# Earlier first-part slot counting in the tile loop, and a reordered VectorE stretch between event search and pair maps

A Trainium2 kernel in raw Bass, reviewed for correctness before it was run.

## The reference

~~~python
import numpy as np
import jax
import jax.numpy as jnp
def _softmax(x, axis=-1):
    return jax.nn.softmax(x, axis=axis)
def _gelu(x):
    return jax.nn.gelu(x, approximate=True)
def _silu(x):
    return jax.nn.silu(x)
def _sigmoid(x):
    return jax.nn.sigmoid(x)
def _layernorm(x, axis=-1, eps=1e-05):
    m = jnp.mean(x, axis=axis, keepdims=True)
    v = jnp.var(x, axis=axis, keepdims=True)
    return (x - m) / jnp.sqrt(v + eps)
def _scatter_add(tgt, idx, src, axis=0):
    return tgt.at[idx].add(src)
def _segment_sum(src, seg, n):
    return jax.ops.segment_sum(src, seg, n)
kernel_name = 'mk_adaln_ffn_d1_seqx_r4_637a3e'
def setup_inputs(seed: int=0):
    np.random.seed(seed)
    _w = jnp.asarray
    def _rec_inputs():
        import jax
        import jax.numpy as jnp
        _rk = jax.random.key(seed)
        x = -0.000125 + 0.9999 * jax.random.normal(jax.random.fold_in(_rk, 1), (32, 64, 256), jnp.float32)
        _lenS = 64 - jax.random.randint(jax.random.fold_in(_rk, 7), (32,), 0, max(1, 64 // 4) + 1, jnp.int32)
        _lenS2 = 64 - jax.random.randint(jax.random.fold_in(_rk, 8), (32,), 0, max(1, 64 // 4) + 1, jnp.int32)
        cond_1024 = jax.random.uniform(jax.random.fold_in(_rk, 11), (32, 256), jnp.float32, 0.0, 0.999927)
        return (x, cond_1024)
    x, cond_1024 = _rec_inputs()
    def _L0_cond_setup():
        import jax, jax.numpy as jnp
        import numpy as np
        DT = 0.001
        key = jax.random.key(seed)
        k1, k2 = jax.random.split(key)
        inputs = jax.random.normal(k1, (16, 512, 256), dtype=jnp.float32)
        initial_state = jax.random.uniform(k2, (16, 256), dtype=jnp.float32)
        return {'inputs': inputs, 'initial_state': initial_state}
    _L0_cond_all = _L0_cond_setup()
    _L0_cond_in = {k: v for k, v in _L0_cond_all.items() if k in ()}
    del _L0_cond_all
    def _L0_ffn_setup():
        import jax, jax.numpy as jnp
        import numpy as np
        HID, FFN, E, K = (256, 1024, 8, 2)
        CAP_FACTOR = 1.25
        key = jax.random.key(seed)
        k1, k2, k3, k4 = jax.random.split(key, 4)
        B, T = (4, 512)
        x = jax.random.normal(k1, (B, T, HID), dtype=jnp.float32)
        router_w = jax.random.normal(k2, (E, HID), dtype=jnp.float32) * 0.02
        w1 = jax.random.normal(k3, (E, HID, FFN), dtype=jnp.float32) * 0.02
        w2 = jax.random.normal(k4, (E, FFN, HID), dtype=jnp.float32) * 0.02
        return {'x': x, 'router_w': router_w, 'w1': w1, 'w2': w2}
    _L0_ffn_all = _L0_ffn_setup()
    _L0_ffn_in = {k: v for k, v in _L0_ffn_all.items() if k in ('router_w', 'w1', 'w2')}
    del _L0_ffn_all
    return {'x': x, 'cond_1024': cond_1024, 'L0_ffn_router_w': _L0_ffn_in['router_w'], 'L0_ffn_w1': _L0_ffn_in['w1'], 'L0_ffn_w2': _L0_ffn_in['w2']}
def reference(x, cond_1024, L0_ffn_router_w, L0_ffn_w1, L0_ffn_w2):
    import jax
    import jax.numpy as jnp
    def _L0_cond_ref(inputs, initial_state):
        import jax, jax.numpy as jnp
        import numpy as np
        DT = 0.001
        rates = jax.nn.relu(inputs) * DT
        c = initial_state[:, None, :] + jnp.cumsum(rates, axis=1)
        fl = jnp.floor(c)
        prev = jnp.concatenate([jnp.floor(initial_state)[:, None, :], fl[:, :-1, :]], axis=1)
        spikes = fl - prev
        return spikes / DT
    def _L0_ffn_ref(x, router_w, w1, w2):
        import jax, jax.numpy as jnp
        import numpy as np
        HID, FFN, E, K = (256, 1024, 8, 2)
        CAP_FACTOR = 1.25
        B, T, H = x.shape
        N = B * T
        x_flat = x.reshape(N, H)
        C = max(1, int(CAP_FACTOR * N / E * K))
        logits = x_flat @ router_w.T
        probs = jax.nn.softmax(logits, axis=-1)
        top_v, top_i = jax.lax.top_k(probs, K)
        top_v = top_v / jnp.sum(top_v, axis=-1, keepdims=True)
        out = jnp.zeros_like(x_flat)
        for k in range(K):
            eid = top_i[:, k]
            gate = top_v[:, k]
            onehot = jax.nn.one_hot(eid, E, dtype=jnp.int32)
            pos = jnp.take_along_axis(jnp.cumsum(onehot, axis=0), eid[:, None], axis=1)[:, 0] - 1
            keep = pos < C
            slot = jnp.where(keep, eid * C + pos, E * C)
            buf = jnp.zeros((E * C + 1, H), dtype=x.dtype).at[slot].add(x_flat * keep[:, None].astype(x.dtype))
            expert_in = buf[:E * C].reshape(E, C, H)
            h = jax.nn.gelu(jnp.einsum('ech,ehf->ecf', expert_in, w1), approximate=False)
            y = jnp.einsum('ecf,efh->ech', h, w2)
            tok = y.reshape(E * C, H)[jnp.minimum(slot, E * C - 1)]
            out = out + tok * (gate * keep.astype(x.dtype))[:, None]
        return out.reshape(B, T, H)
    x = x + _L0_ffn_ref(_L0_cond_ref(x, cond_1024), L0_ffn_router_w, L0_ffn_w1, L0_ffn_w2)
    return x
_drawn_inputs = setup_inputs
def setup_inputs(seed=0):
    import zlib
    import numpy as np
    out = dict(_drawn_inputs(seed))
    spreads = {}
    factors = {}
    for name, (base, spread) in spreads.items():
        noise = np.random.default_rng([zlib.crc32(name.encode()), seed]).standard_normal(out[name].shape)
        drawn = base * np.exp(spread * noise) if base else spread * noise
        out[name] = jnp.asarray(drawn.astype(out[name].dtype))
    for name, factor in factors.items():
        out[name] = (out[name] * factor).astype(out[name].dtype)
    return out
~~~

## The kernel before

This version passed the check below.

Parts that the change does not touch are left out, as marked.

~~~python
from contextlib import ExitStack
import concourse.bass as bass
import numpy as np
from concourse import mybir
F32 = mybir.dt.float32
F32R = mybir.dt.float32r
BF16 = mybir.dt.bfloat16
I32 = mybir.dt.int32
U32 = mybir.dt.uint32
ALU = mybir.AluOpType
ACT = mybir.ActivationFunctionType
AX_X = mybir.AxisListType.X
P = 128
DT = np.float32(0.001)
SPIKE = float(np.float32(1.0) / DT)
TOP_K = 2
CAP_FACTOR = 1.25
HALF_ULP = 2.0 ** -25
RUN_MAX = 0.49
FAR = 4096.0
def adaln_ffn_kernel(nc, x, cond, router_w, w1, w2, out):
    B, T, H = x.shape
    E, _, FFN = w1.shape
    N = B * T
    TILES = N // P
    BPT = P // T
    KC = H // P
    FC = FFN // P
    CAP = max(1, int(CAP_FACTOR * N / E * TOP_K))
    ST = 2
    SLOTS = ST * P
    PAIRS = P
    EVENTS = P
    JM = 8
    D = E // 2
    INFO = PAIRS + JM + 2
    X_MAX = RUN_MAX / (T * float(DT)) - 0.05
    PARTS = ((0, 10), (10, TILES))
    WARM_START = 8
    WARM = (3, 3, 1)
    POOL_TILES = 1
    XG = TILES // 2
    GW = 2 * H
# ... lines 44 to 47 left out
    with ExitStack() as ctx:
        def sb(name, shape, dt=F32):
            return ctx.enter_context(nc.sbuf_tensor(name, shape, dt))
        def psum(name, shape, dt=F32):
            return ctx.enter_context(nc.psum_tensor(name, shape, dt))
        def sem(name):
            return ctx.enter_context(nc.semaphore(name))
# ... lines 55 to 84 left out
        RING = 4
        rate = sb("rate", [P, RING, 2, H])
        theta_tok = sb("theta_tok", [P, TILES, H])
        XW = H + 4
# ... lines 89 to 98 left out
        slot_info = sb("slot_info", [P, ST, 3])
        chan = sb("chan", [P, ST, JM])
        chan_hit = sb("chan_hit", [P, ST, JM])
        hits = sb("hits", [P, ST])
# ... lines 103 to 126 left out
        PI = 4
# ... lines 128 to 140 left out
        WR = 4
# ... lines 142 to 159 left out
        NV = 1 + 1 + ST + 1 + 2 * ST * E
# ... lines 161 to 186 left out
        GQ = 4
        NQ = TILES // GQ
        V = 28
# ... lines 190 to 203 left out
        small_in = sem("small_in")
        x_in = [sem(f"x_in{i}") for i in range(XG)]
        w2_in = [sem(f"w2_in{i}") for i in range(E)]
        copied = sem("copied")
        vec = sem("vec")
        theta_set = sem("theta_set")
        thetas = sem("thetas")
# ... lines 211 to 285 left out
        CUM = [bank[i] for i in range(3)]
        DIF = [bank[3 + i] for i in range(3)]
        TH = [bank[6 + i] for i in range(2)]
# ... lines 289 to 291 left out
        info_ps = bank[6][:, 32:32 + ST * 3].rearrange("p (t i) -> p t i", t=ST)
        keyed_ps = [bank[2 + t][:, 0:H] for t in range(ST)]
        logit_s = bank[4][:, 0:ST * E].rearrange("p (t e) -> p t e", t=ST)
        rank_ps_s = bank[5][:, 0:ST * 2 * E].rearrange("p (t e) -> p t e", t=ST)
# ... lines 296 to 298 left out
        MAP = [bank[i][:, 0:INFO] for i in (0, 1, 6, 7)]
        OUT = [bank[t][:, 0:H] for t in range(ST)]
        HID = [[bank[2], bank[3]], [bank[4], bank[5]]]
        Y = [bank[6][:, 0:H], bank[7][:, 0:H]]
        CH = FC // 2
# ... lines 304 to 311 left out
        def _(sp):
            sp.dma_start(cond3[:, :], cond.unsqueeze(0).to_broadcast([3, B, H])).then_inc(small_in, 16)
            for g in range(XG):
                sp.dma_start(x_sb[:, 2 * g:2 * g + 2, :], x_tiles[:, 2 * g:2 * g + 2, :]).then_inc(x_in[g], 16)
            for e in range(E):
# ... lines 317 to 319 left out
                if e == 1:
                    for g in range(XG):
                        sp.wait_ge(x_in[g], 16)
                    sp.dma_start(out_tiles, x_sb[:, :, :]).then_inc(copied, 16)
# ... lines 324 to 400 left out
                pool.wait_ge(w2_hi_set, e + 1)
                if e >= 2:
                    pool.wait_ge(y_ready, e - 1)
                g.tensor_tensor(w2_lo[:, e % 2, :, :], w2_sb[:, e % WR, :, :], w2_hi[:, e % 3, :, :],
                                ALU.subtract).then_inc(w2_lo_set[e], 1)
            def map_pairs(e):
                for t in range(ST):
                    ins = g.tensor_scalar(slot_map[:, t, e, 0:PAIRS], slot1[:, 0:PAIRS], pair_at[:, t, e:e + 1],
                                          None, ALU.is_equal)
                ins.then_inc(pairs_mapped, 1)
            def gather(d):
                pool.wait_ge(indexed, d + 1)
                g.indirect_dma_start(
                    out=w1_got[:, d, :], out_offset=None, in_=w1_rows[:, :],
                    in_offset=bass.IndirectOffsetOnAxis(ap=w1_index[:, d:d + 1], axis=0),
                    bounds_check=E * H - 1, oob_is_err=False, compute_op=ALU.bypass).then_inc(w1_in[d], 16)
            split_w2(0)
            pool.wait_ge(pair_at_set, 1)
            for e in range(1, 4):
                map_pairs(e)
            gather(0)
            map_pairs(4)
            map_pairs(5)
            gather(1)
            map_pairs(6)
            map_pairs(7)
            gather(2)
            gather(3)
            split_w2(3)
            split_w2(5)
            pool.wait_ge(copied, 16)
            for t in range(ST):
                pool.wait_ge(out_set, t + 1)
                g.indirect_dma_start(
                    out=out_rows[:, :], out_offset=bass.IndirectOffsetOnAxis(ap=out_index[:, t:t + 1], axis=0),
                    in_=ffn_out[:, t, :], in_offset=None, bounds_check=N - 1, oob_is_err=False,
                    compute_op=ALU.add).then_inc(added, 16)
            pool.wait_ge(added, 16 * ST)
        MASKS = 30
        @block.tensor
        def _(pe):
            def keep_warm(n):
                for _ in range(n):
                    nc.tensor.matmul(bank[2][:, 0:4 * P], ones_b[:, :],
                                     ones_b[:, :].unsqueeze(1).to_broadcast([P, 4, P]), start=True, stop=True)
            def spread_theta(g):
                if g >= 2:
                    pe.wait_ge(theta_out, g - 1)
                for i in range(2):
                    j = 2 * g + i
                    mm = nc.tensor.matmul(TH[g % 2][:, i * H:(i + 1) * H],
                                          spread[:, BPT * j:BPT * (j + 1), :].rearrange("k b t -> k (b t)"),
                                          theta3[:, :], start=True, stop=True)
                mm.then_inc(thetas, 1)
            def cumulate(g):
                pe.wait_ge(rates, g + 1)
                if g >= 3:
                    pe.wait_ge(floored, g - 2)
                nc.tensor.matmul(CUM[g % 3][:, 0:GW], cum_seq[:, :],
                                 rate[:, g % RING, :, :].rearrange("p j c -> p (j c)"),
                                 start=True, stop=True).then_inc(cums, 1)
            def difference(g):
                pe.wait_ge(floored, g + 1)
                if g == 2:
                    pe.wait_ge(router_out, 1)
                if g >= 3:
                    pe.wait_ge(counted, 2 * (g - 2))
                nc.tensor.matmul(DIF[g % 3][:, 0:GW], step_seq[:, :],
                                 floors[:, g % RING, :, :].rearrange("p j c -> p (j c)"),
                                 start=True, stop=True).then_inc(diffs, 1)
            def count_active(part):
                lo, hi = PARTS[part]
                pe.wait_ge(act_set, part + 1)
                pe.wait_ge(masks, MASKS)
                if part == 0:
                    pe.wait_ge(theta_out, XG)
                nc.tensor.matmul(within_ps[:, lo:hi], cum_tile[:, :], active[:, lo:hi], start=True, stop=True)
                nc.tensor.matmul(total_ps_s[:, lo:hi], ones_b[:, :], active[:, lo:hi], start=True, stop=True).then_inc(prefixed, 1)
            pe.wait_ge(ones_set, 1)
            keep_warm(WARM_START)
            pe.wait_ge(few_in, 16)
            pe.wait_ge(masks, 6)
            for k in range(KC):
                mm = nc.tensor.transpose(bank[5][:, k * E:(k + 1) * E], router_rows[:, k * P:(k + 1) * P], ident[0:E, 0:E])
            mm.then_inc(router_t, 1)
            keep_warm(4)
            pe.wait_ge(theta_set, 1)
            spread_theta(0)
            spread_theta(1)
            for g in range(XG):
                cumulate(g)
                if g + 2 < XG:
                    spread_theta(g + 2)
                if g:
                    difference(g - 1)
            count_active(0)
            difference(XG - 1)
            def compact_tile(j):
                if j < TILES - POOL_TILES:
                    pe.wait_ge(slotted, j + 1)
                else:
                    pe.wait_ge(slotted2, j + 1 - (TILES - POOL_TILES))
                for k in range(KC):
                    mm = nc.tensor.matmul(slotsT_ps[k], spikes[:, j, k * P:(k + 1) * P], to_slot[:, j, :],
                                          start=(j == 0), stop=(j == TILES - 1))
                return mm
            for j in range(4):
                compact_tile(j)
            count_active(1)
            for j in range(4, TILES):
                mm = compact_tile(j)
            mm.then_inc(compactT, 1)
            pe.wait_ge(router3_set, 1)
            pe.wait_ge(info_set, len(PARTS))
            def take_info(t):
                for j in range(TILES):
                    mm = nc.tensor.matmul(info_ps[:, t, :], to_slot[:, j, t * P:(t + 1) * P], spikes[:, j, H:H + 3],
                                          start=(j == 0), stop=(j == TILES - 1))
                mm.then_inc(informed, 1)
            take_info(0)
            pe.wait_ge(spikesT_out, 1)
            pe.wait_ge(spikesT_out2, 1)
            for t in range(ST):
                for i, k in ((i, k) for i in range(3) for k in range(KC)):
                    mm = nc.tensor.matmul(logit_s[:, t, :], spikesT[:, k, t * P:(t + 1) * P], router3[:, i, k, :],
                                          start=(i == 0 and k == 0), stop=(i == 2 and k == KC - 1))
            mm.then_inc(logits, 1)
            take_info(1)
            for t in range(ST):
                for k in range(KC):
                    mm = nc.tensor.matmul(keyed_ps[t][:, k * P:(k + 1) * P], spikesT[:, k, t * P:(t + 1) * P],
                                          key_diag[:, k, :], start=True, stop=True)
            mm.then_inc(keyed_mm, 1)
            def count_slots(dst, src):
                for t in range(ST):
                    mm = nc.tensor.matmul(dst[:, t, :], cum_tile[:, :], src[:, t, :], start=True, stop=(t == 0))
                    for before_t in range(t):
                        mm = nc.tensor.matmul(dst[:, t, :], ones_b[:, :], src[:, before_t, :],
                                              start=False, stop=(before_t == t - 1))
                return mm
            pe.wait_ge(chose, TOP_K)
            count_slots(rank_ps_s, chosen).then_inc(ranked, 1)
            nc.tensor.matmul(place_ps[:, 0, :], ones_b[:, :], zeros_b[:, :], start=True, stop=False)
            pe.wait_ge(routes, 1)
            for t in range(ST):
                if t:
                    nc.tensor.matmul(place_ps[:, t, :], ones_b[:, :], routed[:, 0, :], start=True, stop=False)
                for u in range(ST):
                    nc.tensor.matmul(place_ps[:, t, 1::2], ones_b[:, :], routed[:, u, 0::2],
                                     start=False, stop=False, skip_group_check=True)
                mm = nc.tensor.matmul(place_ps[:, t, :], cum_tile[:, :], routed[:, t, :], start=False, stop=True)
            mm.then_inc(placed, 1)
            def make_map(d):
                n = 0
                for e in (2 * d, 2 * d + 1):
                    pe.wait_ge(maps_set, e + 1)
                    if e:
                        pe.wait_ge(pairs_mapped, e)
                    for edge in (from_start, from_end):
                        for t in range(ST):
                            mm = nc.tensor.matmul(MAP[d], edge[:, t, e, :], slot_map[:, t, e, :],
                                                  start=(n == 0), stop=(n == 4 * ST - 1))
                            n += 1
                mm.then_inc(mapped, 1)
            def take_pairs():
                pe.wait_ge(info_set2, 1)
                for e in range(E):
                    for t in range(ST):
                        mm = nc.tensor.matmul(pair_ps[:, e, :], slot_map[:, t, e, 0:PAIRS], pair_info[:, t, :, e],
                                              start=(t == 0), stop=(t == ST - 1))
                mm.then_inc(pair_mm, 1)
            def hidden(d):
                pe.wait_ge(w1_in[d], 16)
                pe.wait_ge(map_out, d + 1)
                for half in range(2):
                    if d >= 2:
                        pe.wait_ge(h_done, 4 * (d - 2) + 2 + half + 1)
                    for i in range(CH):
                        f = half * CH + i
                        mm = nc.tensor.matmul(HID[d % 2][half][:, i * PAIRS:(i + 1) * PAIRS],
                                              w1_got[:, d, f * P:(f + 1) * P], ev_pair[:, d, :], start=True, stop=True)
                    mm.then_inc(h_ready, 1)
            def project(e):
                d = e // 2
                if e >= 2:
                    pe.wait_ge(y_set, e - 1)
# ... lines 587 to 682 left out
        def _(act):
# ... lines 684 to 687 left out
            def take_spikes(g):
                act.wait_ge(diffs, g + 1)
                for i in range(2):
                    j = 2 * g + i
                    nc.scalar.activation(spikes[:, j, 0:H], DIF[g % 3][:, i * H:(i + 1) * H], ACT.Copy,
                                         accum_out=count[:, j:j + 1]).then_inc(counted, 1)
            for g in range(XG):
                take_theta(g)
                if g >= 3:
                    take_spikes(g - 3)
            for g in range(XG - 3, XG):
                take_spikes(g)
            act.wait_ge(warm_set, 1)
# ... lines 701 to 746 left out
            act.wait_ge(verdict_set, 1)
            with act.If(act.value_load(verdict[0:1, 0:1]) != P * NV):
                act.sem_inc(h_act, 1)
                with act.Fori(0, TILES) as j:
                    act.wait_ge(g_max, j + 1)
                    nc.scalar.activation(g_e[:, :], logit, ACT.Exp, bias=g_one[:, 1:2]).then_inc(g_exps, 1)
                with act.Fori(0, E * NQ) as step:
                    for f in range(FC):
                        act.wait_ge(h_mm, step * FC + f + 1)
                        if f == 0:
                            act.wait_ge(y_mm, step + 1)
                        nc.scalar.activation(g_h[:, f, :], bank[f % 2][:, 0:GQ * P], ACT.Gelu).then_inc(h_act, 1)
        @block.vector
        def _(dve):
            v = nc.vector
            steps = [0]
            def link(ins):
                steps[0] += 1
                ins.then_inc(vec, 1)
                dve.wait_ge(vec, steps[0])
            def loose(ins):
                steps[0] += 1
                ins.then_inc(vec, 1)
            v.memset(warm[:, 0:1], 0.0).then_inc(warm_set, 1)
            loose(v.memset(carry_f[:, :], 1.0))
            dve.wait_ge(masks, 3)
            loose(v.tensor_copy(spread[:, :, :], ident3[:, :].unsqueeze(2).to_broadcast([3 * B, B, T])))
            dve.wait_ge(small_in, 16)
            link(v.tensor_scalar(theta[:, :], cond3[:, :], -1.0, 1.0, ALU.mult, ALU.add))
            link(v.tensor_scalar(theta[:, :], theta[:, :], -HALF_ULP, None, ALU.add))
            link(v.tensor_copy(theta_hi[:, :], theta[:, :]))
            link(v.tensor_tensor(theta_r[:, :], theta[:, :], theta_hi[:, :], ALU.subtract))
            link(v.tensor_copy(theta_mid[:, :], theta_r[:, :]))
            loose(v.tensor_copy(theta3[0:B, :], theta_hi[0:B, :]))
            loose(v.tensor_copy(theta3[B:2 * B, :], theta_mid[B:2 * B, :]))
            v.tensor_tensor(theta3[2 * B:, :], theta_r[2 * B:, :], theta_mid[2 * B:, :], ALU.subtract).then_inc(theta_set, 1)
            def take_rates(g):
                dve.wait_ge(x_in[g], 16)
                v.tensor_scalar(rate[:, g % RING, :, :], x_sb[:, 2 * g:2 * g + 2, :], 0.0, float(DT),
                                ALU.max, ALU.mult).then_inc(rates, 1)
            def mark_active(part):
                lo, hi = PARTS[part]
                dve.wait_ge(counted, hi)
                v.tensor_scalar(active[:, lo:hi], count[:, lo:hi], 0.5, None, ALU.is_gt).then_inc(act_set, 1)
                v.tensor_copy(spikes[:, lo:hi, H + 2], count[:, lo:hi]).then_inc(info_set, 1)
            def take_slots(part, maps=()):
                lo, hi = PARTS[part]
                dve.wait_ge(act_set, part + 1)
                dve.wait_ge(masks, MASKS)
                dve.wait_ge(prefixed, part + 1)
                loose(v.tensor_tensor_scan(before[:, lo + 1:hi + 1], carry[:, lo:hi], total_ps_s[:, lo:hi],
                                           before[:, lo:lo + 1] if part else 0.0, ALU.mult, ALU.add))
                for j in maps[0:1]:
                    map_slots(j)
                dve.wait_ge(vec, steps[0])
                loose(v.tensor_tensor(rank_t[:, lo:hi], within_ps[:, lo:hi], before[:, lo:hi], ALU.add))
                for j in maps[1:2]:
                    map_slots(j)
                dve.wait_ge(vec, steps[0])
                v.tensor_tensor(slot_of[:, lo:hi], rank_t[:, lo:hi], active[:, lo:hi], ALU.mult).then_inc(slots_set, 1)
                for j in maps[2:3]:
                    map_slots(j)
                dve.wait_ge(slots_set, part + 1)
            def map_slots(j):
                v.tensor_scalar(to_slot[:, j, :], slot1[:, :], slot_of[:, j:j + 1], None, ALU.is_equal).then_inc(slotted, 1)
            take_rates(0)
            take_rates(1)
            dve.wait_ge(router_t, 1)
            v.tensor_copy(routerT[:, :, :], bank[5][:, 0:KC * E].rearrange("p (k e) -> p k e", k=KC)).then_inc(router_out, 1)
            for g in range(XG):
                dve.wait_ge(cums, g + 1)
                dve.wait_ge(theta_out, g + 1)
                if g >= RING:
                    dve.wait_ge(diffs, g - RING + 1)
                v.tensor_tensor(floors[:, g % RING, :, :].rearrange("p j c -> p (j c)"), CUM[g % 3][:, 0:GW],
                                theta_tok[:, 2 * g:2 * g + 2, :].rearrange("p j c -> p (j c)"), ALU.is_ge).then_inc(floored, 1)
                if g + 2 < XG:
                    take_rates(g + 2)
                dve.wait_ge(vec, steps[0])
                if g == 0:
                    dve.wait_ge(router_out, 1)
                    loose(v.tensor_scalar(router_s[:, :, :], routerT[:, :, :], SPIKE, None, ALU.mult))
                if g == 1:
                    loose(v.tensor_copy(router3[:, 0, :, :], router_s[:, :, :]))
                if g == 2:
                    loose(v.tensor_tensor(router_r[:, :, :], router_s[:, :, :], router3[:, 0, :, :], ALU.subtract))
                if g == 3:
                    loose(v.tensor_copy(router3[:, 1, :, :], router_r[:, :, :]))
                if g == 4:
                    v.tensor_tensor(router3[:, 2, :, :], router_r[:, :, :], router3[:, 1, :, :], ALU.subtract).then_inc(router3_set, 1)
                if g == XG - 2:
                    mark_active(0)
            take_slots(0)
            for j in range(4):
                map_slots(j)
            mark_active(1)
            for j in range(4, 7):
                map_slots(j)
            take_slots(1, maps=(7, 8, 9))
            for j in range(10, TILES - POOL_TILES):
                map_slots(j)
            loose(v.tensor_scalar(unused[:, :], slot_no[:, :], before[:, TILES:TILES + 1], FAR, ALU.is_ge, ALU.mult))
            dve.wait_ge(compactT, 1)
            v.tensor_copy(spikesT[:, 1, :], slotsT_ps[1]).then_inc(spikesT_out2, 1)
            dve.wait_ge(logits, 1)
            link(v.tensor_reduce(top_l[:, :], logit_s, AX_X, ALU.max))
            v.tensor_tensor(shifted[:, :, :], logit_s, top_l[:, :].unsqueeze(2).to_broadcast([P, ST, E]),
                            ALU.subtract).then_inc(shift_set, 1)
            dve.wait_ge(informed, ST)
            loose(v.tensor_copy(slot_info[:, :, :], info_ps))
            dve.wait_ge(exps, 1)
            for t in range(ST):
                loose(v.max(best[:, t, :], expo[:, t, :]))
            dve.wait_ge(vec, steps[0] - ST)
            loose(v.scalar_tensor_tensor(token_no[:, :], slot_info[:, :, 1], float(P), slot_info[:, :, 0], ALU.mult, ALU.add))
            dve.wait_ge(vec, steps[0] - 1)
            for t in range(ST):
                loose(v.max_index(best_at[:, t, :], best[:, t, :], expo[:, t, :]))
            dve.wait_ge(vec, steps[0] - ST)
            loose(v.tensor_tensor(inactive[:, :], token_no[:, :], slot_no[:, :], ALU.subtract))
            dve.wait_ge(vec, steps[0] - 1)
            for k in range(TOP_K):
                v.tensor_tensor(chosen[:, :, k * E:(k + 1) * E], eight[:, :].unsqueeze(1).to_broadcast([P, ST, E]),
                                best_at[:, :, k].unsqueeze(2).to_broadcast([P, ST, E]), ALU.is_equal).then_inc(chose, 1)
            dve.wait_ge(vec, steps[0])
            for t in range(ST):
                loose(v.tensor_scalar(base[:, t, :], first_two[:, :], inactive[:, t:t + 1], unused[:, t:t + 1], ALU.mult, ALU.add))
            dve.wait_ge(chose, TOP_K)
            dve.wait_ge(ranked, 1)
            dve.wait_ge(vec, steps[0])
            link(v.tensor_tensor(rank_s[:, :, :], rank_ps_s, base[:, :, :], ALU.add))
            link(v.scalar_tensor_tensor(kept[:, :, :], rank_s[:, :, :], float(CAP), chosen[:, :, :], ALU.is_le, ALU.mult))
            link(v.tensor_tensor(routed[:, :, 0:E], kept[:, :, 0:E], kept[:, :, E:2 * E], ALU.add))
            v.tensor_tensor(routed[:, :, E:2 * E], routed[:, :, 0:E],
                            slot_info[:, :, 2].unsqueeze(2).to_broadcast([P, ST, E]), ALU.mult).then_inc(routes, 1)
            dve.wait_ge(keyed_mm, 1)
            loose(v.max(chan[:, 0, :], keyed_ps[0]))
            dve.wait_ge(routes, 1)
            dve.wait_ge(placed, 1)
            v.tensor_tensor(pair_at[:, :, :], place_ps[:, :, 0:E], routed[:, :, 0:E], ALU.mult).then_inc(pair_at_set, 1)
            loose(v.tensor_tensor(ev_start[:, :, :], place_ps[:, :, E:2 * E], routed[:, :, E:2 * E], ALU.subtract))
            loose(v.tensor_copy(places[:, :, :], place_ps))
            loose(v.max(chan[:, 1, :], keyed_ps[1]))
            dve.wait_ge(vec, steps[0])
            for t in range(ST):
                loose(v.tensor_copy(slot_map[:, t, :, PAIRS:PAIRS + JM], chan[:, t, :].unsqueeze(1).to_broadcast([P, E, JM])))
            loose(v.tensor_copy(slot_map[:, :, :, PAIRS + JM], ev_start[:, :, :]))
            def make_maps(e):
                for t in range(ST):
                    v.tensor_scalar(from_start[:, t, e, :], place[:, :], ev_start[:, t, e:e + 1], None, ALU.is_ge)
                    ins = v.tensor_scalar(from_end[:, t, e, :], place[:, :], places[:, t, E + e:E + e + 1], -1.0, ALU.is_ge, ALU.mult)
                    if e == 0:
                        ins = v.tensor_scalar(slot_map[:, t, e, 0:PAIRS], slot1[:, 0:PAIRS], pair_at[:, t, e:e + 1], None, ALU.is_equal)
                ins.then_inc(maps_set, 1)
            def make_indices(d):
                one = lambda tile: tile[:, d:d + 1]
                dve.wait_ge(mapped, d + 1)
                link(v.tensor_scalar(one(nth), MAP[d][:, PAIRS + JM:PAIRS + JM + 1], -1.0, part[:, 0:1], ALU.mult, ALU.add))
                loose(v.tensor_scalar(one(ev_base), MAP[d][:, INFO - 1:INFO], 2 * d * H - 1 + FAR, None, ALU.add))
                v.scalar_tensor_tensor(nth_chan[:, d, :], eight[:, :], one(nth), MAP[d][:, PAIRS:PAIRS + JM],
                                       ALU.is_equal, ALU.mult, accum_out=one(ev_chan)).then_inc(info_out, 1)
                dve.wait_ge(info_out, d + 1)
                dve.wait_ge(vec, steps[0])
                v.tensor_scalar(one(w1_index), one(ev_chan), one(ev_base), 0.0, ALU.add, ALU.max).then_inc(indexed, 1)
            def split_w2(e):
                dve.wait_ge(w2_hi_set, e + 1)
                if e >= 2:
                    dve.wait_ge(y_ready, e - 1)
                v.tensor_tensor(w2_lo[:, e % 2, :, :], w2_sb[:, e % WR, :, :], w2_hi[:, e % 3, :, :],
                                ALU.subtract).then_inc(w2_lo_set[e], 1)
            def split_h(d):
                for half in range(2):
                    dve.wait_ge(h_done, 4 * d + 2 + half + 1)
                    at = (slice(None), d % 2, slice(half * CH, (half + 1) * CH), slice(None))
                    v.tensor_tensor(hT_lo[at], hT[at], hT_hi[at], ALU.subtract).then_inc(h_lo_set, 1)
            def take_y(e):
                d = e // 2
                dve.wait_ge(y_ready, e + 1)
                if e % 2 == 0:
                    v.tensor_scalar(y_even[:, d % 2, :], Y[0], pair_gate[:, e:e + 1], None, ALU.mult).then_inc(y_set, 1)
                else:
                    dve.wait_ge(y_set, e)
                    v.scalar_tensor_tensor(y[:, d % 2, :], Y[1], pair_gate[:, e:e + 1], y_even[:, d % 2, :],
                                           ALU.mult, ALU.add).then_inc(y_set, 1)
            def split_y(d):
                if d >= 2:
                    dve.wait_ge(combined, ST * (d - 1))
                v.scalar_tensor_tensor(y_hi[:, d % 2, :], Y[1], pair_gate[:, 2 * d + 1:2 * d + 2], y_even[:, d % 2, :],
                                       ALU.mult, ALU.add).then_inc(y_hi_set, 1)
                dve.wait_ge(y_hi_set, d + 1)
                dve.wait_ge(y_set, 2 * d + 2)
                v.tensor_tensor(y_lo[:, d % 2, :], y[:, d % 2, :], y_hi[:, d % 2, :], ALU.subtract).then_inc(y_lo_set, 1)
            make_maps(0)
            make_maps(1)
            make_maps(2)
            loose(v.tensor_tensor(out_index[:, :], token_no[:, :], unused[:, :], ALU.add))
            loose(v.tensor_tensor(top_sum[:, :], best[:, :, 0], best[:, :, 1], ALU.add))
            make_indices(0)
            loose(v.reciprocal(top_inv[:, :], top_sum[:, :]))
            make_maps(3)
            make_maps(4)
            dve.wait_ge(vec, steps[0])
            loose(v.tensor_tensor(gate1[:, :], best[:, :, 0], top_inv[:, :], ALU.mult))
            loose(v.tensor_tensor(gate2[:, :], best[:, :, 1], top_inv[:, :], ALU.mult))
            make_indices(1)
            make_maps(5)
            make_maps(6)
            for k, (dst, gate) in enumerate(((gates_a, gate1), (gates_b, gate2))):
                loose(v.tensor_tensor(dst[:, :, :], kept[:, :, k * E:(k + 1) * E],
                                      gate[:, :].unsqueeze(2).to_broadcast([P, ST, E]), ALU.mult))
            make_indices(2)
            make_maps(7)
            dve.wait_ge(vec, steps[0])
            link(v.tensor_tensor(gates[:, :, :], gates_a[:, :, :], gates_b[:, :, :], ALU.add))
            link(v.tensor_copy(pair_info[:, :, 0, :], gates[:, :, :]))
            link(v.tensor_tensor(gates_r[:, :, :], gates[:, :, :], pair_info[:, :, 0, :], ALU.subtract))
            link(v.tensor_copy(pair_info[:, :, 1, :], gates_r[:, :, :]))
            loose(v.tensor_scalar(pair_info[:, :, 3, :], slot_no[:, :].unsqueeze(2).to_broadcast([P, ST, E]), 1.0, None, ALU.add))
            v.tensor_tensor(pair_info[:, :, 2, :], gates_r[:, :, :], pair_info[:, :, 1, :], ALU.subtract).then_inc(info_set2, 1)
            split_h(0)
            split_w2(1)
            make_indices(3)
            dve.wait_ge(pair_mm, 1)
            link(v.tensor_copy(pairs[:, :, :], pair_ps))
            loose(v.tensor_tensor(pair_slot[:, :], pairs[:, 0::2, 3], pairs[:, 1::2, 3], ALU.add))
            link(v.tensor_tensor(pair_a[:, :], pairs[:, :, 0], pairs[:, :, 1], ALU.add))
            link(v.tensor_tensor(pair_gate[:, :], pair_a[:, :], pairs[:, :, 2], ALU.add))
            take_y(0)
            def map_out_slots(d):
                v.tensor_scalar(to_out[:, d, :], slot1[:, :], pair_slot[:, d:d + 1], None, ALU.is_equal).then_inc(paired, 1)
            map_out_slots(0)
            split_w2(2)
            split_h(1)
            take_y(1)
# ... lines 981 to 986 left out
            C = 1
# ... lines 988 to 1001 left out
            split_w2(7)
            link(v.tensor_scalar(chan_hit[:, :, :], chan[:, :, :], 0.0, None, ALU.is_gt))
            link(v.tensor_reduce(hits[:, :], chan_hit[:, :, :], AX_X, ALU.add))
            loose(v.tensor_tensor(faults[:, C:C + ST], hits[:, :], slot_info[:, :, 2], ALU.not_equal))
# ... lines 1006 to 1011 left out
            dve.wait_ge(x_seen, 1)
            dve.wait_ge(vec, steps[0])
            take_y(6)
            link(v.tensor_scalar(fine[:, :], faults[:, :], 0.0, None, ALU.is_le))
# ... lines 1016 to 1022 left out
            with dve.If(dve.value_load(verdict[0:1, 0:1]) != P * NV):
# ... lines 1024 to 1037 left out
                with dve.Fori(0, TILES) as j:
# ... lines 1039 to 1044 left out
                    dve.wait_ge(gx_in, j * 16 + 16)
                    v.tensor_scalar(g_rate[:, :], g_x[:, :], 0.0, float(DT), ALU.max, ALU.mult).then_inc(g_rates, 1)
                    dve.wait_ge(g_cums, j + 1)
                    for k in range(KC):
# ... lines 1049 to 1064 left out
                    dve.wait_ge(g_logits, j + 1)
                    link(v.tensor_reduce(one(0), logit, AX_X, ALU.max))
                    v.tensor_scalar(one(1), one(0), -1.0, None, ALU.mult).then_inc(g_max, 1)
                    dve.wait_ge(g_exps, j + 1)
                    link(v.tensor_reduce(one(2), g_e[:, :], AX_X, ALU.max))
                    link(v.scalar_tensor_tensor(g_key[:, :], g_e[:, :], one(2), desc[:, :], ALU.is_equal, ALU.mult))
                    link(v.tensor_reduce(one(3), g_key[:, :], AX_X, ALU.max))
                    link(v.tensor_scalar(g_oh[:, 0:E], desc[:, :], one(3), None, ALU.is_equal))
                    link(v.scalar_tensor_tensor(g_e2[:, :], g_oh[:, 0:E], -2.0, g_e[:, :], ALU.mult, ALU.add))
                    link(v.tensor_reduce(one(4), g_e2[:, :], AX_X, ALU.max))
                    link(v.scalar_tensor_tensor(g_key[:, :], g_e2[:, :], one(4), desc[:, :], ALU.is_equal, ALU.mult))
                    link(v.tensor_reduce(one(5), g_key[:, :], AX_X, ALU.max))
                    v.tensor_scalar(g_oh[:, E:2 * E], desc[:, :], one(5), None, ALU.is_equal).then_inc(g_hot, 1)
                    link(v.tensor_tensor(one(6), one(2), one(4), ALU.add))
# ... lines 1079 to 1101 left out
_INS = ["x", "cond_1024", "L0_ffn_router_w", "L0_ffn_w1", "L0_ffn_w2"]
_OUTS = [((32, 64, 256), "float32")]
def kernel(**inputs):
# ... lines 1105 to 1110 left out
    for name in _INS:
        a = _np.ascontiguousarray(inputs[name])
        arrays[f"in_{name}_dram"] = a
        args.append(nc.dram_tensor(f"in_{name}_dram", a.shape, _mybir.dt.from_np(a.dtype), kind="ExternalInput").ap())
    for i, (shape, dtype) in enumerate(_OUTS):
        dt = _mybir.dt.from_np(_np.dtype(dtype))
        args.append(nc.dram_tensor(f"out_{i}_dram", shape, dt, kind="ExternalOutput").ap())
# ... lines 1118 to 1121 left out
~~~

## The change

The change shortens two serial stretches of the routing phase. The active-token prefix count for the first ten tiles moves into the eight-trip tile loop: VectorE marks activity at trip 5 and computes slots at trip 6, while TensorE issues the count before the last `cumulate`. Later, both event searches `v.max(chan[:, t, :], keyed_ps[t])` run while TensorE still computes placements. The wait before the slot-map copies then only has to cover those searches, so the copies follow the placement evacuation without a stall.

~~~diff
--- before.py
+++ after.py
@@ -487,14 +487,15 @@
             pe.wait_ge(theta_set, 1)
             spread_theta(0)
             spread_theta(1)
             for g in range(XG):
+                if g == XG - 1:
+                    count_active(0)
                 cumulate(g)
                 if g + 2 < XG:
                     spread_theta(g + 2)
                 if g:
                     difference(g - 1)
-            count_active(0)
             difference(XG - 1)
             def compact_tile(j):
                 if j < TILES - POOL_TILES:
                     pe.wait_ge(slotted, j + 1)
@@ -833,11 +834,12 @@
                 if g == 3:
                     loose(v.tensor_copy(router3[:, 1, :, :], router_r[:, :, :]))
                 if g == 4:
                     v.tensor_tensor(router3[:, 2, :, :], router_r[:, :, :], router3[:, 1, :, :], ALU.subtract).then_inc(router3_set, 1)
+                if g == XG - 3:
+                    mark_active(0)
                 if g == XG - 2:
-                    mark_active(0)
-            take_slots(0)
+                    take_slots(0)
             for j in range(4):
                 map_slots(j)
             mark_active(1)
             for j in range(4, 7):
@@ -879,16 +881,16 @@
             link(v.tensor_tensor(routed[:, :, 0:E], kept[:, :, 0:E], kept[:, :, E:2 * E], ALU.add))
             v.tensor_tensor(routed[:, :, E:2 * E], routed[:, :, 0:E],
                             slot_info[:, :, 2].unsqueeze(2).to_broadcast([P, ST, E]), ALU.mult).then_inc(routes, 1)
             dve.wait_ge(keyed_mm, 1)
-            loose(v.max(chan[:, 0, :], keyed_ps[0]))
+            for t in range(ST):
+                loose(v.max(chan[:, t, :], keyed_ps[t]))
             dve.wait_ge(routes, 1)
             dve.wait_ge(placed, 1)
             v.tensor_tensor(pair_at[:, :, :], place_ps[:, :, 0:E], routed[:, :, 0:E], ALU.mult).then_inc(pair_at_set, 1)
             loose(v.tensor_tensor(ev_start[:, :, :], place_ps[:, :, E:2 * E], routed[:, :, E:2 * E], ALU.subtract))
             loose(v.tensor_copy(places[:, :, :], place_ps))
-            loose(v.max(chan[:, 1, :], keyed_ps[1]))
-            dve.wait_ge(vec, steps[0])
+            dve.wait_ge(vec, steps[0] - 2)
             for t in range(ST):
                 loose(v.tensor_copy(slot_map[:, t, :, PAIRS:PAIRS + JM], chan[:, t, :].unsqueeze(1).to_broadcast([P, E, JM])))
             loose(v.tensor_copy(slot_map[:, :, :, PAIRS + JM], ev_start[:, :, :]))
             def make_maps(e):
~~~

## The check

The check is the build for the chip, then a run in the instruction-level simulator with its race detector on. The run must end, and the outputs must be finite and agree with the reference within bounds. The ways it can end:

A. it passes
B. a data race: two accesses to the same memory (SBUF, PSUM or DRAM) that nothing orders, a PSUM bank conflict among them
C. a semaphore race: a wait that different increments can meet, or an increment or clear that is not ordered with a wait and can change what the wait sees
D. deadlock or hang: instructions wait on each other for ever, whether the build finds the cycle, the simulator stops, or the run times out
E. NaN or inf turns up in an output or on the way
F. wrong values: finite, but they differ from the reference by more than the check allows
G. a read of memory that was never written or still holds another tile's data, or an access out of bounds
H. the build refuses the kernel: no space, an operand or instruction that the hardware rules do not allow, or a check of the builder such as low-precision accumulation
I. the chip stops the program with an error

## The review, before the run

Sizes: N = 2048, TILES = 16, XG = 8, PARTS = (0,10) and (10,16), ST = 2, E = 8.

**Deadlock in the tile loop.**
- `mark_active(0)` now runs in VectorE trip 5 and waits `counted` >= 10, which is `take_spikes(0..4)`.
- `take_spikes(4)` needs `diffs` >= 5. TensorE issues `difference(4)` in its trip 5, needing `floored` >= 5 and `counted` >= 4. Both are already available.
- ScalarE runs `take_theta(7)` before `take_spikes(4)`. `spread_theta(7)` is issued in TensorE trip 5, before `difference(4)`.
- VectorE trip 6 waits `prefixed` >= 1. TensorE gets there after `cumulate(6)` and `difference(5)`. These need `rates` >= 7, `floored` >= 6 and `counted` >= 6, all produced by the end of VectorE trip 5.
- `cumulate(7)` needs `rates` >= 8; `take_rates(7)` precedes `mark_active(0)` in trip 5. No cycle found.
- `masks` >= 30 is awaited slightly earlier. Its producers are not shown, but mask building should not depend on the last trip.

**PSUM in the tile loop.**
- `count_active(0)` still waits `theta_out` >= 8, so both TH banks are evacuated. That wait suggests that the two 16-column count outputs sit in one of the TH banks.
- The matmuls issued next use banks 1 (`cumulate(7)`), 3 and 4 (`difference(6)` and `difference(7)`), so VectorE can read the counts meanwhile.
- `count_active(1)` waits `act_set` >= 2. VectorE raises that only after `take_slots(0)` has waited on `slots_set`. Safe.

**Compaction.** `slotted` still rises only after the loop, hence after all eight floors. Its counts per tile are unchanged. Safe.

**Event search.** `keyed_mm` is raised after both keyed matmul groups, so reading `keyed_ps[1]` earlier is ordered after its write. The bank of `place_ps` is not shown. A conflict would need it to share bank 3, which is unlikely.

**The `vec` wait before the slot-map copies.** This place deserves the least trust. Let s be the count before the searches.
- The two `v.max` raise `vec` to s+1 and s+2.
- `pair_at` raises only `pair_at_set`.
- `ev_start` is s+3 and `places` is s+4.
- `dve.wait_ge(vec, steps[0] - 2)` therefore waits for s+2, exactly the two searches.

The two copies of `chan` into `slot_map` are covered. The next line is `slot_map[:, :, :, PAIRS + JM]` copied from `ev_start[:, :, :]`, and it reads the result of s+3. No wait reaches s+3.

`make_maps(0)` follows with no VectorE wait. It reads `ev_start`, `places` (s+4) and `pair_at`. The old wait on `steps[0]` covered all of these, because the second `v.max` came last and VectorE completes in order. Now that search precedes all three producers, so its completion says nothing about them.

Program order on VectorE does not close this. The Trainium skill's "VectorE: DVE Perf Modes" page states that the pipeline drain between VectorE operations does not make a read after a write safe without a semaphore. It also reports that one intervening operation removed the stale read on silicon. With `places` and two copies in between, the simulated values may well be right.

A detector of unordered accesses has no such ordering edge to use. The kernel itself follows that rule: `token_no` waits for `slot_info` across two interposed `v.max`, and `gate1` waits for `top_inv` across two whole `make_maps`. The smallest repair is to wait for s+4 before the `ev_start` copy, for example `dve.wait_ge(vec, steps[0] - ST)` after the two `chan` copies. In-order completion then covers `pair_at` as well.

**Cross-engine readers.** TensorE waits `maps_set` and Pool waits `pair_at_set`, both raised by or after the writers. Safe.

**Numerics, shapes, dtypes.** No operand, shape or dtype is altered. The called helpers are defined before the loop. Safe.

Chances: A 0.12, B 0.80, C 0.01, D 0.03, E 0.005, F 0.015, G 0.01, H 0.005, I 0.005.

Forecast: B

## The result

The version failed with a data race.

~~~text
RaceCondition: Single-core race (core 0)
READ(ev_start) without proper synchronization with prior op WRITE(ev_start) which is DVE instruction #81, but this READ is only synchronized with DVE instructions through #79.
Prior Instruction I-1460 : DVE TensorTensor out=[dt.float32@ev_start_set:[[16, 128], [1, 16]]] in=[dt.float32@bank4_set+72:[[512, 128], [16, 2], [1, 8]], dt.bfloat16@routed_set+8:[[32, 128], [16, 2], [1, 8]]] op=AluOpType.subtract  update:S[vec]++1
Current Instruction I-1465 : DVE TensorCopy out=[dt.bfloat16@slot_map_set+136:[[2208, 128], [138, 16]]] in=[dt.float32@ev_start_set:[[16, 128], [1, 16]]]  update:S[vec]++1
~~~

## The repair

A later version passed the same check. Against the failing version:

~~~diff
--- before.py
+++ after.py
@@ -886,18 +886,19 @@
                 loose(v.max(chan[:, t, :], keyed_ps[t]))
             dve.wait_ge(routes, 1)
             dve.wait_ge(placed, 1)
             v.tensor_tensor(pair_at[:, :, :], place_ps[:, :, 0:E], routed[:, :, 0:E], ALU.mult).then_inc(pair_at_set, 1)
             loose(v.tensor_tensor(ev_start[:, :, :], place_ps[:, :, E:2 * E], routed[:, :, E:2 * E], ALU.subtract))
             loose(v.tensor_copy(places[:, :, :], place_ps))
             dve.wait_ge(vec, steps[0] - 2)
             for t in range(ST):
                 loose(v.tensor_copy(slot_map[:, t, :, PAIRS:PAIRS + JM], chan[:, t, :].unsqueeze(1).to_broadcast([P, E, JM])))
+            dve.wait_ge(vec, steps[0] - ST)
             loose(v.tensor_copy(slot_map[:, :, :, PAIRS + JM], ev_start[:, :, :]))
             def make_maps(e):
                 for t in range(ST):
                     v.tensor_scalar(from_start[:, t, e, :], place[:, :], ev_start[:, t, e:e + 1], None, ALU.is_ge)
                     ins = v.tensor_scalar(from_end[:, t, e, :], place[:, :], places[:, t, E + e:E + e + 1], -1.0, ALU.is_ge, ALU.mult)
                     if e == 0:
                         ins = v.tensor_scalar(slot_map[:, t, e, 0:PAIRS], slot1[:, 0:PAIRS], pair_at[:, t, e:e + 1], None, ALU.is_equal)
                 ins.then_inc(maps_set, 1)
             def make_indices(d):
~~~

## Why

**The fault.** Let `steps[0]` be s just before the two event searches. In the changed code VectorE issues, in order:

- `loose(v.max(chan[:, t, :], keyed_ps[t]))` for t = 0 and 1, which raise `vec` to s+1 and s+2;
- the product into `pair_at`, which raises only `pair_at_set`;
- the subtraction into `ev_start`, which raises `vec` to s+3;
- `loose(v.tensor_copy(places[:, :, :], place_ps))`, which raises it to s+4.

At that point `steps[0]` is s+4, so `dve.wait_ge(vec, steps[0] - 2)` waits for s+2. That is enough for the two copies out of `chan` that follow. It is not enough for the next line, `loose(v.tensor_copy(slot_map[:, :, :, PAIRS + JM], ev_start[:, :, :]))`, which reads the result of s+3. `loose` raises `vec` without waiting on it, so no wait on VectorE reaches the subtraction before that read.

The message agrees with the count. It gives the write of `ev_start` as DVE instruction #81 and says the read is synchronized only through #79. Counting back from #81 over the lines above, `pair_at` is #80 and the second `v.max` is #79, the last instruction covered by s+2. The current instruction is the `TensorCopy` from `ev_start` into `slot_map` at offset 136, and PAIRS + JM = 128 + 8 = 136.

**Why the earlier version passed.** There the second `v.max` came after `pair_at`, `ev_start` and `places`, and `dve.wait_ge(vec, steps[0])` waited for it. One wait covered `chan` and all three earlier results. The change moved the search ahead of those three and cut the wait to the searches alone. The wait still fitted its nearest readers and lost the readers further down.

**What else lost its order.** `make_maps(0)` follows with no VectorE wait and reads `ev_start`, `places` and, for e = 0, `pair_at`. By the code these reads were also left uncovered. The run stopped at the first report, so whether the detector would have named them is not run.

**The repair.** It adds one line, `dve.wait_ge(vec, steps[0] - ST)`, after the two `chan` copies. `steps[0]` is then s+6 and ST is 2, so the wait is for s+4, the completion of `places`. That covers `ev_start` at s+3. It also covers `pair_at`, which is issued before both, as the old wait did. The passing run shows that the detector accepts this for the `make_maps` reads too.

This is a cure, since the reader now waits for its producer's completion. The two copies of `chan` are still not made to wait for `places`, which was the aim of the change; no run here times either version.

**What the repair leaves in place.** The passing version keeps the earlier `mark_active(0)` and `take_slots(0)`, the earlier `count_active(0)`, both searches ahead of the wait on `placed`, and the `steps[0] - 2` wait. The two runs differ only in the added line. None of those is therefore by itself a fault that this check sees, and the first wait is right for what directly follows it.

**Not settled.** The failing run shows no output values. Whether the simulated numbers would have agreed with the reference is not run.

## On a chip

The Trainium skill's "VectorE: DVE Perf Modes" page says that VectorE's drain does not make a same-engine read after a write safe without a semaphore, so the chip gives no order here either. The same page reports that one intervening VectorE operation removed the stale read in its measurement, and here `places` and two copies stand between, so actual harm looks unlikely but is not ruled out. No run on a chip is shown for any version.

## The review in hindsight

The review named the fault, the line and the letter. The step that decided it was giving each `loose` call its own value of `vec` (s+1, s+2, s+3, s+4) and reading `steps[0] - 2` as s+2. It then followed the readers past the two copies that the wait was meant for: "No wait reaches s+3." The tool reported that same read.

It also separated likely values from ordering. It noted that the interposed operations might well leave the numbers right, and still held that the detector "has no such ordering edge to use". It put F at 0.015.

Its suggested repair, `dve.wait_ge(vec, steps[0] - ST)` after the two `chan` copies, is the line the passing version adds.

One of the points left on likelihood: "The bank of `place_ps` is not shown", with a clash in bank 3 called unlikely. The tool message later shows the subtraction reading bank 4, while `keyed_ps` uses banks 2 and 3, so the doubt closes as the review guessed.

## What to carry to other kernels

When a producer moves ahead of others on the same engine, list everything that the old wait on its completion covered, not only its own readers. With waits written relative to a running count, give every increment a number and check each reader down to a wait that covers its producer, including readers inside helpers called later. Instructions on one VectorE queue still need a wait or an explicit drain between a write and a later read. A shortened wait can be right for the next two lines and wrong for the third.
